# A change to a kernel

A Trainium2 kernel in raw Bass. Each change is traced through the code before it is run; then its result is given, and at the end why.

## The inputs

From the reference program:

~~~python
kernel_name = 'mk_flamingo_gated_d1_seqx_r4_81cfc3'
~~~

The reference program's inputs, by name, type and shape:

~~~text
x: float32 [16, 256, 512]
ctx_2048: float32 [16, 256, 512]
g_xattn: float32 [1]
g_ffn: float32 [1]
L0_xattn_Wi: float32 [1536, 16]
L0_xattn_bi: float32 [16]
L0_xattn_Wf: float32 [1536, 16]
L0_xattn_bf: float32 [16]
L0_xattn_ln_scale: float32 [512]
L0_ffn_input_ids: int32 [4, 256]
L0_ffn_gate_w: float32 [16, 512]
L0_ffn_gate_b: float32 [16]
L0_ffn_W1: float32 [16, 352, 512]
L0_ffn_W3: float32 [16, 352, 512]
L0_ffn_W2: float32 [16, 512, 352]
L0_ffn_Ws1: float32 [352, 512]
L0_ffn_Ws3: float32 [352, 512]
L0_ffn_Ws2: float32 [512, 352]
~~~

## The kernel

This version passes the check below. Parts that the changes do not touch are left out, as marked.

~~~python
from contextlib import ExitStack
import numpy as np
import concourse.bass as bass
from concourse import mybir
F32 = mybir.dt.float32
F32R = mybir.dt.float32r
BF16 = mybir.dt.bfloat16
U32 = mybir.dt.uint32
ACT = mybir.ActivationFunctionType
ALU = mybir.AluOpType
AX = mybir.AxisListType
P = 128
B, S, D = 16, 256, 512
NH, DH = 16, 32
# ... lines 15 to 19 left out
HB = B // 2
# ... lines 21 to 50 left out
def setup_stage(nc, g, d):
    with ExitStack() as ctx:
        a = Pools(nc, ctx)
        wkv = a.sb("wkv", [P, 2, DC, 2 * NH])
        loaded, const, ch = map(a.sem, ("s0_loaded", "s0_const", "s0_chain"))
# ... lines 56 to 93 left out
        def _(dve):
            dve.wait_ge(loaded, 16 * 3)
            nc.vector.tensor_tensor(g.wc[:, :, :], wkv[:, 0, :, :], wkv[:, 1, :, :], ALU.add).then_inc(ch, 1)
def norm_project_stage(nc, g, d, first):
    tag = "g" if first else "r"
    PAIRS = B // 2
    with ExitStack() as ctx:
# ... lines 101 to 110 left out
        chain, var_ready, rs_ready, xn_ready, turned, xt_ready, projected, part_ready, folded, kept = map(
            a.sem, [f"{tag}_{n}" for n in ("chain", "var_ready", "rs_ready", "xn_ready", "turned", "xt_ready",
                                           "projected", "part_ready", "folded", "kept")])
        if first:
# ... lines 115 to 119 left out
            emptied = a.sem("g_emptied")
            later_in = a.sem("g_later_in")
        else:
            emptied = xt_ready
# ... lines 124 to 127 left out
        def run(eng, step, drain, chain=None, per=0):
            for r in range(R0):
                step(0, r, False)
            with eng.Fori(0, LOOPS) as i:
                if chain:
                    chain.enter(i, per)
                for r in range(R0, R0 + 2):
                    step(i, r, False)
                if chain:
                    chain.leave(LOOPS)
# ... lines 138 to 181 left out
        def _(dve):
            ch = Chain(dve, chain)
            def measure(i, r):
# ... lines 185 to 195 left out
                ch.link(nc.vector.tensor_scalar(var[:, s, :], mv[:, s, :, 1], LN_EPS, None, ALU.add))
# ... lines 197 to 226 left out
        def _(pe):
            def turn(i, r):
                p, s = 2 * i + r, r % 2
                pe.wait_ge(xn_ready, p + 1)
                for k in range(2):
                    if r >= 1:
                        pe.wait_ge(emptied, 2 * p + k - 1)
# ... lines 234 to 276 left out
        def _(act):
# ... lines 278 to 280 left out
            def copy(i, r):
                p = 2 * i + r
                for k in range(2):
# ... lines 284 to 288 left out
                    if first:
                        nc.scalar.activation(g.qT_all[:, bass.ds(n * DC, DC), :], psT[k][:, :, :],
                                             ACT.Copy).then_inc(emptied, 1)
# ... lines 292 to 322 left out
def log1p_exp(nc, c, e, log_u, poly, mask):
    nc.vector.tensor_scalar(mask, e, SMALL_E, None, ALU.is_lt)
    c.link(nc.vector.tensor_scalar(poly, e, -0.25, 1.0 / 3.0, ALU.mult, ALU.add))
    c.link(nc.vector.tensor_tensor(poly, poly, e, ALU.mult))
    c.link(nc.vector.scalar_tensor_tensor(out=poly, in0=poly, scalar=0.5, in1=e, op0=ALU.subtract, op1=ALU.mult))
    c.link(nc.vector.scalar_tensor_tensor(out=poly, in0=poly, scalar=1.0, in1=e, op0=ALU.add, op1=ALU.mult))
    c.link(nc.vector.copy_predicated(log_u, mask.bitcast(U32), poly))
def gate_stage(nc, g, d):
    with ExitStack() as ctx:
# ... lines 332 to 343 left out
        chain, abs_ready, e_ready, exps_go, exps, ex_turned, saved = map(
            a.sem, ["gt_" + n for n in ("chain", "abs", "e", "exps_go", "exps", "ex_turned", "saved")])
        parts_ready, tanh_ready, part_made, rest_ready = map(a.sem, ("gt_parts", "gt_tanh", "gt_part_made", "gt_rest"))
# ... lines 347 to 349 left out
        def _(dve):
            c = Chain(dve, chain)
# ... lines 352 to 354 left out
            for k in range(2):
                dve.wait_ge(head_in[k], 16)
                last = nc.vector.tensor_scalar(f[:, k, :], head[:, k, 1, :], g.bias[:, 1:2], None, ALU.add)
# ... lines 358 to 364 left out
            for k in range(2):
                c.link(nc.vector.tensor_tensor_scan(F[:, k, :], ones[:, :], f[:, k, :], 0.0, ALU.mult, ALU.add))
                c.link(nc.vector.scalar_tensor_tensor(out=am[:, k, 0, :], in0=head[:, k, 0, :], scalar=g.bias[:, 0:1],
                                                      in1=F[:, k, :], op0=ALU.add, op1=ALU.subtract))
                c.link(nc.vector.tensor_tensor_scan(M[:, k, :], am[:, k, 0, :], am[:, k, 0, :], -3.0e38, ALU.max, ALU.max))
                nc.vector.tensor_scalar(am[:, k, 1, :], M[:, k, :], -1.0, None, ALU.mult)
                c.link(nc.vector.tensor_tensor(m[:, k, :], F[:, k, :], M[:, k, :], ALU.add))
                nc.vector.sem_inc(exps_go, 1)
                for q in range(3 if k == 1 else 0):
                    src = (am if q == 0 else rest)[:, k, :, :]
                    c.link(nc.vector.tensor_copy(parts[:, k, :, q, :], src))
                    if q < 2:
                        c.link(nc.vector.tensor_tensor(rest[:, k, :, :], src, parts[:, k, :, q, :], ALU.subtract))
            nc.vector.sem_inc(parts_ready, 1)
            for k in range(2):
                dve.wait_ge(ex_turned, k + 1)
                nc.vector.tensor_copy(g.tmE[:, :, k * P:(k + 1) * P], psE[k][:, :, :])
        @block.scalar
        def _(act):
            nc.scalar.activation(g.tanh[:, :], g.branch[:, :], ACT.Tanh).then_inc(tanh_ready, 1)
            act.wait_ge(abs_ready, 1)
            nc.scalar.activation(e[:, :, :], poly[:, :, :], ACT.Exp, scale=-1.0).then_inc(e_ready, 1)
            act.wait_ge(e_ready, 1)
            nc.scalar.activation(lu[:, :, :], e[:, :, :], ACT.Ln, bias=1.0).then_inc(e_ready, 1)
            for k in range(2):
                act.wait_ge(exps_go, k + 1)
                nc.scalar.activation(ex[:, k, 0, :], am[:, k, 0, 0:P], ACT.Exp, bias=am[:, k, 1, P - 1:P])
                nc.scalar.activation(ex[:, k, 1, :], am[:, k, 1, P:S], ACT.Exp, bias=M[:, k, P - 1:P])
                nc.scalar.activation(ex[:, k, 2:4, :].rearrange("p a t -> p (a t)"), m[:, k, :], ACT.Exp,
                                     scale=-1.0).then_inc(exps, 1)
                for q in range(3 if k == 0 else 0):
                    if q > 0:
                        act.wait_ge(rest_ready, q)
                    nc.scalar.activation(parts[:, 0, :, q, :], (am if q == 0 else rest)[:, 0, :, :],
                                         ACT.Copy).then_inc(part_made, 1)
        @block.tensor
        def _(pe):
            for k in range(2):
                pe.wait_ge(exps, k + 1)
                for n, q in enumerate((0, 2, 3)):
                    last = nc.tensor.transpose(psE[k][:, n, :], ex[:, k, q, :], g.ident[:, :])
                last.then_inc(ex_turned, 1)
        @block.gpsimd
        def _(pool):
            nc.gpsimd.memset(g.aml[:, :, :], 1.0)
            nc.gpsimd.memset(g.amr[:, :, :], 1.0)
            for q in range(2):
                pool.wait_ge(part_made, q + 1)
                nc.gpsimd.tensor_tensor(rest[:, 0, :, :], (am if q == 0 else rest)[:, 0, :, :], parts[:, 0, :, q, :],
                                        ALU.subtract).then_inc(rest_ready, 1)
        @block.sync
        def _(sp):
            for k in range(2):
                sp.dma_start(head[:, k, :, :], d.gt.rearrange("w b h t -> (b h) w t")[k * P:(k + 1) * P]).then_inc(head_in[k], 16)
            for k in range(2):
                sp.wait_ge(exps, k + 1)
                sp.dma_start(d.em.rearrange("b h t -> (b h) t")[k * P:(k + 1) * P], ex[:, k, 1, :]).then_inc(saved, 16)
                if k == 0:
                    sp.wait_ge(part_made, 3)
                else:
                    sp.wait_ge(parts_ready, 1)
                for w in range(2):
                    sp.dma_start(d.am[w].rearrange("q b h t -> (b h) q t")[k * P:(k + 1) * P], parts[:, k, w, :, :]).then_inc(saved, 16)
            sp.wait_ge(saved, 96)
def attention_stage(nc, g, d):
    with ExitStack() as ctx:
        a = Pools(nc, ctx)
        kT = [a.sb(f"kT{u}", [P, DC, S]) for u in range(2)]
        qst = [a.sb(f"qst{u}", [P, DC, S]) for u in range(2)]
        ctxs = [a.sb(f"ctxs{u}", [P, 2, D]) for u in range(2)]
        emb = a.sb("emb", [P, DC, P])
        qsc = a.sb("qsc", [P, DC, P])
        kkw = a.sb("kkw", [P, NH, DH])
        vals = a.sb("vals", [P, 2, NH, DH])
        aml, amr = g.aml, g.amr
        dec = [a.sb(f"dec{c}", [P, 4, 4, P]) for c in range(2)]
        state = a.sb("state", [P, DC, 4, DH])
        back_w = a.sb("back_w", [P, 4, DH + 1])
        outT = a.sb("outT", [P, DC, P])
        numc = [a.sb(f"numc{c}", [P, NH, DH]) for c in range(2)]
        sq = a.sb("sq", [P, NH, DH])
        sm = a.sb("sm", [P, 2, 5, NH])
        psQ = a.ps("psQ", [P, 4, 512])
# ... lines 448 to 457 stand in the diff
        kT_in = [a.sem(f"at_kT_in{u}") for u in range(2)]
        q_in = [a.sem(f"at_q_in{u}") for u in range(2)]
        am_in = [a.sem(f"at_am_in{c}") for c in range(2)]
        block = ctx.enter_context(nc.Block())
# ... lines 462 to 477 stand in the diff
            with eng.Fori(0, LOOPS) as i:
                if chain_obj:
                    chain_obj.enter(i, per)
                for r in range(R0, R0 + RPL):
                    step(i, r, False)
                if chain_obj:
                    chain_obj.leave(LOOPS)
            step(LOOPS, R0, True)
            drain(LOOPS, R0)
        def batch(i, r):
            return 2 * i + r // 2
        @block.sync
        def _(sp):
            def load_keys(b, u):
                sp.dma_start(kT[u][:, :, :], d.ctxT[bass.ds(b, 1)].rearrange("b (c p) t -> p (b c) t", p=P)).then_inc(kT_in[u], 16)
                sp.dma_start(qst[u][:, :, :], g.qT_all[:, bass.ds(b * DC, DC), :]).then_inc(q_in[u], 16)
            def load_ctx(b, u):
                sp.dma_start(ctxs[u][:, :, :], d.ctx[bass.ds(b, 1)].rearrange("b (c p) d -> p (b c) d", p=P)).then_inc(ctx_in[u], 16)
            def load_em(b):
                for k in range(4):
                    src = d.em[bass.ds(b, 1)].rearrange("b (g k) t -> k b g t", k=4)[k]
                    sp.dma_start(emb[32 * k:32 * k + 32, :, :], src.broadcast_to([32, DC, P])).then_inc(em_in, 16)
            def load_decay(b, c):
                lo = 32 * c
                sp.dma_start(aml[lo + 3:lo + 6, :, :], d.am[0][:, bass.ds(b, 1), :, c * P:(c + 1) * P].rearrange(
                    "q b h t -> q (b h) t")).then_inc(am_in[c], 16)
                sp.dma_start(amr[lo:lo + 3, :, :], d.am[1][:, bass.ds(b, 1), :, c * P:(c + 1) * P].rearrange(
                    "q b h t -> q (b h) t")).then_inc(am_in[c], 16)
            def decays_done(n):
                i, r = (0, n) if n < R0 else divmod(n - R0, RPL)
                return uses(i, r if n < R0 else r + R0, LAST2 + 1) + 1
            load_decay(0, 0)
            load_keys(0, 0)
            load_ctx(0, 0)
            load_decay(0, 1)
            load_em(0)
            load_ctx(1, 1)
            for b in range(1, B):
                if b >= 2:
                    sp.wait_ge(qk_done, 2 * b - 2)
                    sp.wait_ge(qsc_ready, b - 1)
                load_keys(b, b % 2)
                sp.wait_ge(filled, decays_done(2 * b - 2))
                load_decay(b, 0)
                sp.wait_ge(qsc_ready, b)
                load_em(b)
                if b + 1 < B:
                    sp.wait_ge(v_ready, 2 * b)
                    sp.wait_ge(kk_ready, b)
                    load_ctx(b + 1, (b + 1) % 2)
                sp.wait_ge(filled, decays_done(2 * b - 1))
                load_decay(b, 1)
        @block.tensor
        def _(pe):
            def ring_free(use):
                pe.wait_ge(emptied, use - 1)
            def decay(i, r, k, out):
                c = r % 2
                if k == 0:
                    pe.wait_ge(am_in[c], 64 * i + 32 * (r // 2 + 1))
                for gg in range(4):
                    h = 4 * gg + k
                    nc.tensor.matmul(out[:, gg * P:(gg + 1) * P], aml[32 * c:32 * c + 6, h, :], amr[32 * c:32 * c + 6, h, :],
                                     start=(gg == 0), stop=(gg == 3), skip_group_check=True)
                nc.tensor.matmul(out[:, :], g.identb[:, :], g.causal[:, :, :].rearrange("p a t -> p (a t)"), start=False,
                                 stop=True, skip_group_check=True).then_inc(filled, 1)
            def queries(i, r):
                n, u, c = 4 * i + r, (r // 2) % 2, r % 2
                if c == 0:
                    pe.wait_ge(kT_in[u], 16 * i + 16 * (r // 4 + 1))
                    pe.wait_ge(q_in[u], 16 * i + 16 * (r // 4 + 1))
                if r >= 1:
                    pe.wait_ge(c_done, 4 * n)
                for gg in range(4):
                    for k in range(4):
                        last = nc.tensor.matmul(psQ[:, k, gg * P:(gg + 1) * P], kT[u][32 * k:32 * k + 32, gg, c * P:(c + 1) * P],
                                                qst[u][32 * k:32 * k + 32, gg, c * P:(c + 1) * P], start=True, stop=True)
                last.then_inc(qk_done, 1)
            def values(i, r, out):
                b, c = batch(i, r), r % 2
                if c == 1:
                    pe.wait_ge(qsc_ready, b + 1)
                    for gg in range(4):
                        last = nc.tensor.matmul(out[:, gg * P:(gg + 1) * P], state[:, gg, :, :].rearrange("p h d -> p (h d)"),
                                                qsc[:, gg, :], start=(gg == 0), stop=False, skip_group_check=True)
                    last.then_inc(inter_done, 1)
                pe.wait_ge(v_ready, 2 * b + c + 1)
                for gg in range(4):
                    for k in range(4):
                        last = nc.tensor.matmul(out[32 * k:32 * k + 32, gg * P:(gg + 1) * P], vals[:, c, 4 * gg + k, :],
                                                dec[c][:, k, gg, :], start=(c == 0 and gg == 0), stop=True,
                                                skip_group_check=True)
                last.then_inc(filled, 1)
            def gather_state(i, r, out):
                b = batch(i, r)
                pe.wait_ge(kk_ready, b + 1)
                pe.wait_ge(v_ready, 2 * b + 1)
                for gg in range(4):
                    for k in range(4):
                        h = 4 * gg + k
                        last = nc.tensor.matmul(out[32 * k:32 * k + 32, gg * DH:(gg + 1) * DH], kkw[:, h, :],
                                                vals[:, 0, h, :], start=True, stop=True)
                last.then_inc(filled, 1)
            def back(i, r, out_use):
                n = 4 * i + r
                pe.wait_ge(emptied, out_use + 1)
                if r >= 1:
                    pe.wait_ge(o_taken, n)
                for gg in range(4):
                    at = (gg % 2) * 132
                    last = nc.tensor.matmul(psO[:, gg // 2, at:at + 132], outT[:, gg, :],
                                            back_w[:, :, :].rearrange("p k e -> p (k e)"), start=True, stop=True)
                last.then_inc(back_done, 1)
            def step(i, r, is_last):
                use = lambda j: uses(i, r, j)
                queries(i, r)
                for k in range(2):
                    ring_free(use(LAST2 + k))
                    decay(i, r, 2 + k, bank(r, LAST2 + k))
# ... lines 597 to 606 stand in the diff
                if r >= 1:
                    back(i, r - 1, use(OUT))
                if not is_last:
                    ring_free(use(next2(r) + 1))
# ... lines 611 to 619 stand in the diff
            run(pe, None, 0, step, drain)
        @block.scalar
        def _(act):
            def exps(r, k, use, src):
                act.wait_ge(filled, use + 1)
                nc.scalar.activation(dec[r % 2][:, k, :, :].rearrange("p a t -> p (a t)"), src[:, :],
                                     ACT.Exp).then_inc(emptied, 1)
            def keep_output(use, src):
                act.wait_ge(filled, use + 1)
                nc.scalar.activation(outT[:, :, :].rearrange("p c t -> p (c t)"), src[:, :], ACT.Copy).then_inc(emptied, 1)
            def keep_state(use, src):
                act.wait_ge(filled, use + 1)
                for k in range(4):
                    last = nc.scalar.activation(state[32 * k:32 * k + 32, :, k, :],
                                                src[32 * k:32 * k + 32, 0:DC * DH].rearrange("p (g e) -> p g e", e=DH),
                                                ACT.Copy, scale=SCALE)
                last.then_inc(emptied, 1)
            def square(i, r):
                n = 4 * i + r
                act.wait_ge(back_done, n + 1)
                if r >= 1:
                    act.wait_ge(red_done, n)
                o = psO[:, :, 0:264].rearrange("p a (h e) -> p a h e", e=DH + 1)[:, :, :, 0:DH]
                nc.scalar.activation(sq[:, :, :].rearrange("p (a h) d -> p a h d", a=2), o, ACT.Square).then_inc(sq_ready, 1)
            def step(i, r, is_last):
                use = lambda j: uses(i, r, j)
                for k in range(2):
# ... lines 647 to 662 stand in the diff
            act.wait_ge(state_zero, 1)
            run(act, None, 0, step, drain)
        @block.vector
        def _(dve):
            c_ = Chain(dve, chain)
            def tm(kind, i, r):
                return g.tmE[:, kind, bass.ds(batch(i, r) * NH, NH)].rearrange("p (a h) -> p a h", a=2)
            def weigh(i, r, k, use):
                n, c = 4 * i + r, r % 2
                dve.wait_ge(emptied, use + 1)
                if k == 0:
                    dve.wait_ge(qk_done, n + 1)
                dk = dec[c][:, k, :, :].rearrange("p a t -> p (a t)")
                nc.vector.scalar_tensor_tensor(out=dk, in0=psQ[:, k, :], scalar=SCALE, in1=dk,
                                               op0=ALU.mult, op1=ALU.mult).then_inc(c_done, 1)
            def take(i, r):
# ... lines 679 to 684 stand in the diff
                nc.vector.tensor_tensor(numc[c][:, :, :].rearrange("p (a h) d -> p a h d", a=2), o[:, :, :, 0:DH],
                                        g.coef[:, :].rearrange("p (a h d) -> p a h d", a=2, d=DH), ALU.mult)
                c_.link(nc.vector.scalar_tensor_tensor(out=half(0), in0=total, scalar=-1.0, in1=tm(1 + c, i, r),
                                                       op0=ALU.mult, op1=ALU.max))
                c_.link(nc.vector.tensor_tensor(half(1), total, half(0), ALU.max))
                nc.vector.sem_inc(o_taken, 1)
                c_.link(nc.vector.tensor_scalar(v[:, 1, :], v[:, 1, :], CELL_EPS, None, ALU.add))
                nc.vector.scalar_tensor_tensor(out=v[:, 2, :], in0=v[:, 1, :], scalar=CELL_EPS, in1=v[:, 1, :],
                                               op0=ALU.mult, op1=ALU.mult)
                c_.link(nc.vector.tensor_reduce(v[:, 3, :], sq[:, :, :], AX.X, ALU.add))
                nc.vector.sem_inc(red_done, 1)
                nc.vector.scalar_tensor_tensor(out=v[:, 4, :], in0=v[:, 3, :], scalar=1.0 / DH, in1=v[:, 2, :],
                                               op0=ALU.mult, op1=ALU.add).then_inc(ve_ready, 1)
            def residual(i, r):
# ... lines 699 to 705 stand in the diff
                    return uses(i, r, LAST2 + k - 2)
                return uses(i, r - 1, next2(r - 1) + k) if r > 0 else k
# ... lines 708 to 720 stand in the diff
        def _(pool):
            c_ = Chain(pool, pch)
            c_.link(nc.gpsimd.memset(back_w[:, :, :], -1.0 / DH))
            for pattern, base, sign, compare, fill in (
                    ([[-DH, 4], [-1, DH + 1]], 0, 1, ALU.not_equal, 1.0 - 1.0 / DH),
                    ([[-DH, 4], [0, DH + 1]], 0, 1, ALU.is_ge, 0.0),
                    ([[DH, 4], [0, DH + 1]], DH - 2, -1, ALU.is_ge, 0.0)):
                c_.link(nc.gpsimd.affine_select(out=back_w[:, :, :], in_=back_w[:, :, :], compare_op=compare, fill=fill,
                                                base=base, pattern=pattern, channel_multiplier=sign))
            c_.link(nc.gpsimd.memset(back_w[:, :, DH:DH + 1], 0.0))
            nc.gpsimd.affine_select(out=back_w[:, :, DH:DH + 1], in_=back_w[:, :, DH:DH + 1], compare_op=ALU.not_equal,
                                    fill=1.0, base=1 - DH, pattern=[[-DH, 4], [0, 1]],
                                    channel_multiplier=1).then_inc(weights_set, 1)
            c_.link(nc.gpsimd.memset(vals[:, :, :, DH - 1:DH], 1.0))
            def keys(i, r):
# ... lines 736 to 748 stand in the diff
                b, u = batch(i, r), (r // 2) % 2
                pool.wait_ge(q_in[u], 16 * i + 16 * (r // 4 + 1))
                pool.wait_ge(em_in, 128 * i + 64 * (r // 2 + 1))
                if r >= 2:
                    pool.wait_ge(inter_done, b)
                nc.gpsimd.tensor_tensor(qsc[:, :, :], qst[u][:, :, P:S], emb[:, :, :], ALU.mult).then_inc(qsc_ready, 1)
            def normalise(i, r):
                n = 4 * i + r
                v = sm[:, r % 2]
                pool.wait_ge(ve_ready, n + 1)
                c_.link(nc.gpsimd.tensor_tensor(v[:, 4, :], v[:, 4, :], g.neghalf[:, 0:NH], ALU.pow))
                nc.gpsimd.tensor_tensor(numc[r % 2][:, :, :], numc[r % 2][:, :, :],
                                        v[:, 4, :].rearrange("p (h o) -> p h o", o=1).broadcast_to([P, NH, DH]),
                                        ALU.mult).then_inc(t_ready, 1)
# ... lines 763 to 776 stand in the diff
        a = Pools(nc, ctx)
        ab, e, lu, mask, sp, score, sel, tmp, pos = [a.sb("rt_" + n, [P, NT, E]) for n in
                                                     ("ab", "e", "lu", "mask", "sp", "score", "sel", "tmp", "pos")]
        oh = a.sb("rt_oh", [P, 2, NT, E])
        chosen = a.sb("rt_chosen", [P, NT, E], BF16)
        tot, keep, upto = [a.sb("rt_" + n, [P, E, NT]) for n in ("tot", "keep", "upto")]
        top = a.sb("rt_top", [P, NT, 8])
        topi = a.sb("rt_topi", [P, NT, 8], U32)
        idx, gk, pk, ok, slot = [a.sb("rt_" + n, [P, 2, NT]) for n in ("idx", "gk", "pk", "ok", "slot")]
        den = a.sb("rt_den", [P, NT])
        ps_before = a.ps("rt_before", [P, NT, E])
        ps_total = a.ps("rt_total", [P, NT, E])
        chain, abs_ready, e_ready, sp_ready, score_ready, chosen_ready, counted = map(
            a.sem, ["rt_" + n for n in ("chain", "abs", "e_ready", "sp_ready", "score_ready", "chosen_ready", "counted")])
        w_high, gk_ready, pool_chain = a.sem("rt_w_high"), a.sem("rt_gk"), a.sem("rt_pool")
        picked = a.sb("rt_picked", [P, 2, NT, E])
        w_pieces = [(g.raw13[:, c, :], g.w13[0][:, c, :], g.w13[1][:, c, :]) for c in range(DC)]
        w_pieces += [(g.raw2[:, 0:FC - 1, :], g.w2[0][:, 0:FC - 1, :], g.w2[1][:, 0:FC - 1, :]),
                     tuple(w[0:FLAST, FC - 1, :] for w in (g.raw2, g.w2[0], g.w2[1]))]
        block = ctx.enter_context(nc.Block())
        @block.gpsimd
        def _(pool):
            for n, (whole, high, low) in enumerate(w_pieces):
                pool.wait_ge(w_high, n + 1)
                nc.gpsimd.tensor_tensor(low, whole, high.bitcast(F32), ALU.subtract)
            c = Chain(pool, pool_chain)
            pool.wait_ge(chosen_ready, 1)
            every = score[:, :, :].rearrange("p (o t) e -> p o t e", o=1).broadcast_to([P, 2, NT, E])
            c.link(nc.gpsimd.tensor_tensor(picked[:, :, :, :], every, oh[:, :, :, :], ALU.mult))
            n = E // 2
            while n > 1:
                c.link(nc.gpsimd.tensor_tensor(picked[:, :, :, 0:n], picked[:, :, :, 0:n], picked[:, :, :, n:2 * n], ALU.add))
                n //= 2
            nc.gpsimd.tensor_tensor(gk[:, :, :], picked[:, :, :, 0], picked[:, :, :, 1], ALU.add).then_inc(gk_ready, 1)
        @block.vector
        def _(dve):
            c = Chain(dve, chain)
            l = g.logits[:, :, :]
            nc.vector.scalar_tensor_tensor(out=ab[:, :, :], in0=l, scalar=-1.0, in1=l, op0=ALU.mult,
                                           op1=ALU.max).then_inc(abs_ready, 1)
            dve.wait_ge(e_ready, 2)
            log1p_exp(nc, c, e[:, :, :], lu[:, :, :], ab[:, :, :], mask[:, :, :])
            nc.vector.scalar_tensor_tensor(out=sp[:, :, :], in0=l, scalar=0.0, in1=lu[:, :, :], op0=ALU.max,
                                           op1=ALU.add).then_inc(sp_ready, 1)
            dve.wait_ge(score_ready, 1)
            bias = g.gate_b[:, :].rearrange("p (o e) -> p o e", o=1).broadcast_to([P, NT, E])
            c.link(nc.vector.tensor_tensor(sel[:, :, :], score[:, :, :], bias, ALU.add))
            for t in range(NT):
                last = nc.vector.max(top[:, t, :], sel[:, t, :])
            c.link(last)
            for t in range(NT):
                last = nc.vector.max_index(topi[:, t, :], top[:, t, :], sel[:, t, :])
            c.link(last)
            ids = g.eiota[:, :].rearrange("p (o e) -> p o e", o=1).broadcast_to([P, NT, E])
            for k in range(2):
                c.link(nc.vector.tensor_copy(idx[:, k, :], topi[:, :, k]))
                mine = idx[:, k, :].rearrange("p (t o) -> p t o", o=1).broadcast_to([P, NT, E])
                c.link(nc.vector.tensor_tensor(oh[:, k, :, :], ids, mine, ALU.is_equal))
            nc.vector.tensor_tensor(chosen[:, :, :], oh[:, 0, :, :], oh[:, 1, :, :], ALU.add).then_inc(chosen_ready, 1)
            c.link(nc.vector.memset(keep[:, :, :], 1.0))
            c.link(nc.vector.memset(keep[:, :, 0:1], 0.0))
            dve.wait_ge(counted, 1)
            c.link(nc.vector.tensor_copy(tot[:, :, :], ps_total[:, :, :].rearrange("p t e -> p e t")))
            flat = lambda x: x[:, :, :].rearrange("p e t -> p (e t)")
            c.link(nc.vector.tensor_tensor_scan(flat(upto), flat(keep), flat(tot), 0.0, ALU.mult, ALU.add))
            c.link(nc.vector.tensor_tensor(upto[:, :, :], upto[:, :, :], tot[:, :, :], ALU.subtract))
            c.link(nc.vector.tensor_tensor(pos[:, :, :], upto[:, :, :].rearrange("p e t -> p t e"), ps_before[:, :, :], ALU.add))
            for k in range(2):
                c.link(nc.vector.tensor_tensor(tmp[:, :, :], pos[:, :, :], oh[:, k, :, :], ALU.mult))
                c.link(nc.vector.tensor_reduce(pk[:, k, :], tmp[:, :, :], AX.X, ALU.add))
            c.link(nc.vector.tensor_scalar(ok[:, :, :], pk[:, :, :], float(CAP), None, ALU.is_lt))
            dve.wait_ge(gk_ready, 1)
            c.link(nc.vector.tensor_tensor(den[:, :], gk[:, 0, :], gk[:, 1, :], ALU.add))
            c.link(nc.vector.reciprocal(den[:, :], den[:, :]))
            c.link(nc.vector.tensor_tensor(gk[:, :, :], gk[:, :, :],
                                           den[:, :].rearrange("p (o t) -> p o t", o=1).broadcast_to([P, 2, NT]), ALU.mult))
            c.link(nc.vector.scalar_tensor_tensor(out=g.weight[:, :, :], in0=gk[:, :, :], scalar=g.tanh[:, 1:2],
                                                  in1=ok[:, :, :], op0=ALU.mult, op1=ALU.mult))
            c.link(nc.vector.scalar_tensor_tensor(out=slot[:, :, :], in0=idx[:, :, :], scalar=float(CAP), in1=pk[:, :, :],
                                                  op0=ALU.mult, op1=ALU.add))
            c.link(nc.vector.tensor_scalar(ok[:, :, :], ok[:, :, :], -NOWHERE, NOWHERE, ALU.mult, ALU.add))
            c.link(nc.vector.tensor_tensor(slot[:, :, :], slot[:, :, :], ok[:, :, :], ALU.add))
# ... lines 859 to 911 left out
def ffn_part(nc, g, d, b, a, kind, prev):
    shared, sending, collecting = kind != "experts", kind == "send", kind == "collect"
    COUNT = HB if shared else E
    FIRST = HB if collecting else 0
# ... lines 916 to 927 left out
    names += ["idx_ready", "hold", "chain", "done"] if collecting else []
# ... lines 929 to 939 left out
    def run(eng, step, chain=None, per=0):
        for r in range(R0):
            step(0, r, False)
        with eng.Fori(0, LOOPS) as i:
            if chain:
                chain.enter(i, per)
            for r in range(R0, R0 + 2):
                step(i, r, False)
            if chain:
                chain.leave(LOOPS)
# ... lines 950 to 960 left out
    def sync(sp, finish):
# ... lines 962 to 982 left out
        if shared:
            if sending:
                load_weights(sp, g, d, 0)
            if collecting:
# ... lines 987 to 990 left out
                def step(i, r, is_last):
                    q = 2 * i + r
                    if r >= 2:
                        leave(q + (FIRST - 2), 1, 2 * q - 1)
# ... lines 995 to 997 left out
                leave(q + (FIRST - 2), 1, 2 * q - 1)
                leave(q + (FIRST - 1), 1, 2 * q)
# ... lines 1000 to 1030 left out
    def tensor(pe, finish):
# ... lines 1032 to 1068 left out
        def back(i, r):
            q = 2 * i + r
            w, h = w2[wslot(r)], hs[r % 2]
            pe.wait_ge(s["hl_ready"], 3 * q + 3)
            if collecting:
                pe.wait_ge(s["wl2"], 2)
                pe.wait_ge(s["wh2"], 2)
            elif not sending:
                pe.wait_ge(s["wl2"], 2 * q + 2)
                pe.wait_ge(s["wh2"], 2 * q + 2)
            for j in range(2):
                if r >= 1:
                    pe.wait_ge(s["y_taken" if shared else "y_staged"], 2 * q - 1 + j)
                elif prev:
                    pe.wait_ge(prev.s["y_taken" if prev.shared else "y_staged"], 2 * prev.COUNT - 1 + j)
                for k in range(FC):
                    n = rows[k]
                    for p, (hp, wp) in enumerate(((0, 0), (0, 1), (1, 0))):
                        last = nc.tensor.matmul(psY[j][:, :], h[hp][0:n, k, j * P:(j + 1) * P], w[wp][0:n, k, :],
                                                start=(k == 0 and p == 0), stop=(k == FC - 1 and p == 2))
                last.then_inc(s["y_done"], 1)
# ... lines 1090 to 1094 left out
        def step(i, r, is_last):
# ... lines 1096 to 1100 left out
            if r >= 1:
                back(i, r - 1)
        run(pe, step)
        return lambda: back(END[0], END[1] - 1)
# ... lines 1105 to 1160 left out
    def vector(dve, finish):
        ch = Chain(dve, s["chain"]) if collecting else None
# ... lines 1163 to 1166 left out
        def fetch(i, r):
# ... lines 1168 to 1172 left out
            for j in range(2):
                last = normed(xrows[r % 2][:, j, :], 2 * q + (2 * FIRST + j))
# ... lines 1175 to 1197 left out
        def add(i, r):
            q = 2 * i + r
            for j in range(2):
                dve.wait_ge(s["y_done"], 2 * q + j + 1)
                x = row(2 * q + (2 * FIRST + j))
                nc.vector.scalar_tensor_tensor(out=x, in0=psY[j][:, :], scalar=g.tanh[:, 1:2], in1=x, op0=ALU.mult,
                                               op1=ALU.add).then_inc(s["y_taken"], 1)
# ... lines 1205 to 1213 left out
        def collect(b, k, n):
            dve.wait_ge(got_in[k], 64 * n)
            for e in range(2):
                for j in range(2):
                    x = row(2 * b + j)
                    last = nc.vector.scalar_tensor_tensor(out=x, in0=got[k][:, e, j, :],
                                                          scalar=g.weight[:, e, bass.ds(2 * b + j, 1)], in1=x,
                                                          op0=ALU.mult, op1=ALU.add)
# ... lines 1222 to 1224 left out
        if collecting:
            index(0, 0)
            index(FIRST, 1)
# ... lines 1228 to 1233 left out
        def step(i, r, is_last):
# ... lines 1235 to 1237 left out
            if collecting and r >= 2:
                dve.wait_ge(s["y_taken"], 2 * q - 2)
                collect(q + (FIRST - 2), 1, q - 1)
                index(q + (FIRST - 1), 1)
# ... lines 1242 to 1262 left out
            if collecting:
                collect(q, 0, q + 1)
                index(q + FIRST if is_last else q + 1, 0)
# ... lines 1266 to 1269 left out
            if shared and r >= 1:
                add(i, r - 1)
        def drain():
            i, r = END
            q = 2 * i + r
            if shared:
                add(i, r - 1)
            if collecting:
                dve.wait_ge(s["y_taken"], 2 * q)
                collect(q + (FIRST - 2), 1, q - 1)
                collect(q + (FIRST - 1), 0, q + 1)
# ... lines 1281 to 1344 left out
        send.after = experts
# ... lines 1346 to 1382 left out
            before = a.sb("before", [P, P], BF16)
# ... lines 1384 to 1464 left out
~~~

## The check

Each version is built for the chip and then run in the instruction-level simulator with its race detector on. The run must end, and the outputs must be finite and agree with the reference within bounds. A version can fail by a data race, a semaphore race, a deadlock, NaN or inf, wrong values, a read of memory that it has not written, or a refusal by the build. The simulator fills memory that was never written with NaN and refuses most reads of bytes that still belong to an earlier tile.

## Change 1, to the kernel above

~~~diff
--- before.py
+++ after.py
@@ -448,10 +448,10 @@
         ring = [a.ps(f"ring{k}", [P, 512]) for k in range(2)]
         psO = a.ps("psO", [P, 2, 512])
         (filled, emptied, v_ready, qk_done, c_done, inter_done, back_done, sq_ready, o_taken, red_done, ve_ready,
-         t_ready, kk_ready, qsc_ready, state_zero, weights_set, chain, pch) = map(
+         x_done, t_ready, kk_ready, qsc_ready, state_zero, weights_set, chain, pch) = map(
             a.sem, ["at_" + n for n in (
                 "filled", "emptied", "v_ready", "qk_done", "c_done", "inter_done", "back_done", "sq_ready", "o_taken",
-                "red_done", "ve_ready", "t_ready", "kk_ready", "qsc_ready", "state_zero", "weights_set", "chain",
+                "red_done", "ve_ready", "x_done", "t_ready", "kk_ready", "qsc_ready", "state_zero", "weights_set", "chain",
                 "pool")])
         ctx_in = [a.sem(f"at_ctx_in{u}") for u in range(2)]
         em_in = a.sem("at_em_in")
@@ -462,16 +462,14 @@
         R0, RPL, LOOPS = 3, 4, 7
         assert R0 + RPL * LOOPS + 1 == NT
         USES = 22
-        FIRST = (2, 7, 12, 18, 23, 29, 34)
+        FIRST = (2, 6, 12, 17, 23, 28, 34)
         LAST2, OUT, STATE = 0, 2, 3
         def next2(r):
-            return 4 - r % 2 if r > 0 else 3
+            return 3 + r % 2 if r > 0 else 2
         def bank(r, j):
             return ring[(FIRST[r] + j) % 2]
         def uses(i, r, j):
             return USES * i + FIRST[r] + j
-        def state_use(i, r):
-            return uses(i, r, STATE if r > 0 else STATE - 1)
         def run(eng, chain_obj, per, step, drain):
             for r in range(R0):
                 step(0, r, False)
@@ -597,10 +595,9 @@
                 if r >= 1:
                     ring_free(use(OUT))
                     values(i, r - 1, bank(r, OUT))
-                if r % 2 == 0:
-                    j = STATE if r > 0 else STATE - 1
-                    ring_free(use(j))
-                    gather_state(i, r, bank(r, j))
+                if r % 2 == 1:
+                    ring_free(use(STATE))
+                    gather_state(i, r, bank(r, STATE))
                 if not is_last:
                     ring_free(use(next2(r)))
                     decay(i, r + 1, 0, bank(r, next2(r)))
@@ -611,9 +608,9 @@
                     decay(i, r + 1, 1, bank(r, next2(r) + 1))
             def drain(i, r):
                 pe.wait_ge(c_done, 4 * NT)
-                ring_free(uses(i, r, OUT + 1))
-                values(i, r, bank(r, OUT + 1))
-                back(i, r, uses(i, r, OUT + 1))
+                ring_free(uses(i, r, STATE + 1))
+                values(i, r, bank(r, STATE + 1))
+                back(i, r, uses(i, r, STATE + 1))
             for k in range(2):
                 decay(0, 0, k, ring[k])
             pe.wait_ge(weights_set, 1)
@@ -647,16 +644,15 @@
                     exps(r, 2 + k, use(LAST2 + k), bank(r, LAST2 + k))
                 if r >= 1:
                     keep_output(use(OUT), bank(r, OUT))
-                if r % 2 == 0:
-                    j = STATE if r > 0 else STATE - 1
-                    keep_state(use(j), bank(r, j))
+                if r % 2 == 1:
+                    keep_state(use(STATE), bank(r, STATE))
                 if not is_last:
                     for k in range(2):
                         exps(r + 1, k, use(next2(r) + k), bank(r, next2(r) + k))
                 if r >= 1:
                     square(i, r - 1)
             def drain(i, r):
-                keep_output(uses(i, r, OUT + 1), bank(r, OUT + 1))
+                keep_output(uses(i, r, STATE + 1), bank(r, STATE + 1))
                 square(i, r)
             for k in range(2):
                 exps(0, k, k, ring[k])
@@ -679,6 +675,8 @@
                 n, c = 4 * i + r, r % 2
                 v = sm[:, r % 2]
                 dve.wait_ge(sq_ready, n + 1)
+                if r >= 2:
+                    dve.wait_ge(x_done, n - 1)
                 o = psO[:, :, 0:264].rearrange("p a (h e) -> p a h e", e=DH + 1)
                 total = o[:, :, :, DH]
                 half = lambda k: v[:, k, :].rearrange("p (a h) -> p a h", a=2)
@@ -699,7 +697,8 @@
                 n = 4 * i + r
                 dve.wait_ge(t_ready, n + 1)
                 x = g.xres[:, bass.ds(n, 1), :].rearrange("p a d -> p (a d)")
-                nc.vector.tensor_tensor(x, x, numc[r % 2][:, :, :].rearrange("p h d -> p (h d)"), ALU.add)
+                nc.vector.tensor_tensor(x, x, numc[r % 2][:, :, :].rearrange("p h d -> p (h d)"),
+                                        ALU.add).then_inc(x_done, 1)
             nc.vector.memset(state[:, :, :, :], 0.0).then_inc(state_zero, 1)
             def decay_use(i, r, k):
                 if k >= 2:
@@ -708,13 +707,13 @@
             def step(i, r, is_last):
                 for k in range(4):
                     weigh(i, r, k, decay_use(i, r, k))
+                if r >= 1:
+                    take(i, r - 1)
                 if r >= 2:
                     residual(i, r - 2)
-                if r >= 1:
-                    take(i, r - 1)
             def drain(i, r):
+                take(i, r)
                 residual(i, r - 1)
-                take(i, r)
                 residual(i, r)
             run(dve, c_, 4 * 4, step, drain)
         @block.gpsimd
@@ -736,13 +735,15 @@
                 b, u = batch(i, r), (r // 2) % 2
                 pool.wait_ge(ctx_in[u], 16 * i + 16 * (r // 4 + 1))
                 if r >= 2:
-                    pool.wait_ge(emptied, state_use(i, r - 2) + 1)
+                    pool.wait_ge(filled, uses(i, r - 1, STATE) + 1)
                 kw = g.tmE[:, 0, bass.ds(b * NH, NH)].rearrange("p (h o) -> p h o", o=1).broadcast_to([P, NH, DH])
                 nc.gpsimd.tensor_tensor(kkw[:, :, :], ctxs[u][:, 0, :].rearrange("p (h d) -> p h d", d=DH), kw,
                                         ALU.mult).then_inc(kk_ready, 1)
             def lift_values(i, r, c):
                 b, u = batch(i, r), (r // 2) % 2
                 v = ctxs[u][:, c, :].rearrange("p (h d) -> p h d", d=DH)
+                if c == 1 and r >= 2:
+                    pool.wait_ge(filled, uses(i, r, OUT) + 1)
                 nc.gpsimd.tensor_tensor(vals[:, c, :, 0:DH - 1], v[:, :, 0:DH - 1],
                                         v[:, :, DH - 1:DH].broadcast_to([P, NH, DH - 1]), ALU.subtract).then_inc(v_ready, 1)
             def scale_queries(i, r):
@@ -763,14 +764,14 @@
             keys(0, 0)
             lift_values(0, 0, 0)
             def step(i, r, is_last):
-                if r >= 1:
-                    normalise(i, r - 1)
                 if r % 2 == 0:
                     lift_values(i, r, 1)
                     scale_queries(i, r)
                 elif not is_last:
                     keys(i, r + 1)
                     lift_values(i, r + 1, 0)
+                if r >= 1:
+                    normalise(i, r - 1)
             run(pool, c_, 4, step, normalise)
 def routing_stage(nc, g, d):
     with ExitStack() as ctx:
~~~

### Trace

1. The diff, hunk by hunk.
- Semaphores: `x_done` is added to both the name list and the target list, in the same position.
- Ring tables: `FIRST` becomes (2, 6, 12, 17, 23, 28, 34), `next2` becomes 3 + r%2 (2 at r = 0), and `state_use` is removed.
- PE step: `gather_state` moves from even r to odd r, at `use(STATE)`.
- PE drain: `values` and `back` move from use OUT+1 to use STATE+1.
- ACT: `keep_state` moves to odd r, and the drain's `keep_output` moves to STATE+1.
- DVE: `take` waits on `x_done`, `residual` increments it, and `take` now precedes `residual`.
- Pool: the waits in `keys` and `lift_values` change to `filled`, and `normalise` moves to the end of the step.

2. Do the ring numbers still tile? Each step uses LAST2 (2), OUT if r ≥ 1, STATE if r is odd, then two next uses unless it is last.
- r=0: 2,3,4,5.
- r=1: 6,7,8 (OUT),9 (STATE),10,11.
- r=2: 12,13,14,15,16.
- r=3: 17 to 22, with OUT 19 and STATE 20.
- r=4: 23 to 27.
- r=5: 28 to 33.
- r=6: 34 to 38.

The next trip's r=3 begins at 22+17 = 39, as required. 22 is even, so bank parity repeats each trip. The last step is (7,3), n=31, with uses 171,172, OUT 173, STATE 174. The drain uses 154+21 = 175. The table is consistent, and the PE and ACT orders agree.

3. What do the counters mean? Every use gets one `filled` from PE and one `emptied` from ACT, so use u has been emptied when `emptied` ≥ u+1. `ring_free(use)` waits `emptied >= use - 1`, so it only guarantees uses 0 to use−2. The immediately preceding use may still be in flight, in the other bank.

4. Pool waits. `keys(i, r)` waits `filled >= uses(i, r-1, STATE) + 1`. From step 1 it is `keys(0,2)`: filled ≥ 10, the gather of step 1. From step 3 it is `keys(0,4)`: filled ≥ 21. That gather is the last reader of the old `kkw`. `vals[:, 0]` is read by `values` at OUT and by that gather, both of which precede that increment in PE order, and matmuls complete in program order according to the Trainium skill's page on TensorE. `lift_values` with c=1 waits for OUT of the same even step, which is the previous batch's c=1 `values`: at r=2, filled ≥ 15. Both overwrites are ordered.

5. DVE and `x_done`. `take(n)` waits `x_done >= n - 1`, that is, residuals 0 to n−2. In step N the DVE runs `take(N-1)` and then `residual(N-2)`; `take(N-1)` needs residuals up to N−3, issued in step N−1. At N=3: `take(2)` needs x_done ≥ 1, and `residual(0)` ran in step 2. In the drain, `take(31)` needs 30, and step 31 issued `residual(29)`, the thirtieth. The wait closes the reuse of `numc` and `sm`: residual n−2 waited on `t_ready`, which follows `normalise(n-2)`.

6. Can the new orders form a cycle? Pool step N may wait for PE's OUT or STATE of step N, and only then runs `normalise(N-1)`. PE step N needs `c_done` 4N (weighs of step N−1), `o_taken` N−1 (from `take(N-2)` in DVE step N−1) and ring slots from ACT. `take(N-2)` needs residuals up to N−4, hence `normalise(N-4)` from Pool step N−3. ACT's `square(N-1)` needs `red_done` N−1, again from `take(N-2)`. `gather_state` at step 2b+1 needs `kk_ready` b+1, issued in Pool step 2b−1 after gather b−1. Each dependency goes to an earlier point. SP's waits on `qsc_ready` b and `v_ready` 2b need Pool step 2b−2 only, while the loads they precede are needed later. No cycle is found.

7. Is `state` written before it is read, mid-loop? `keep_state` for batch b runs in step 2b+1, and `values` for c=1 of batch b runs in step 2b+2. For batch 0: gather at use 9; `values` at use 14 after `ring_free(14)`, emptied ≥ 13. That includes use 9, released by `last.then_inc(emptied, 1)`. For a middle trip at r=4: state at use 20, OUT at use 25, emptied ≥ 24, which covers 20. The two next uses and two LAST2 uses between them provide the distance. In the other direction, `keep_state` waits for a `filled` that follows the old state reads in PE order. All full steps are safe.

8. The last batch has no such distance. At (7,3), batch(7,3)=15, PE issues `gather_state` at use 174. Since `is_last` is true, no next decays follow. The drain then issues `ring_free(175)`, so PE needs emptied ≥ 174, meaning uses 0 to 173. `keep_state` for use 174 is the increment that makes emptied 175, so it is not required.
Then `values(7,3)` has c=1 and reads `state[:, gg, :, :]` as the stationary operand.

9. Does another wait on PE cover it? Between the gather and that read there are these:
- `back(i, r - 1, use(OUT))`: emptied ≥ 174, and `o_taken` ≥ 30, which comes from takes 0 to 29.
- `pe.wait_ge(c_done, 4 * NT)`: c_done ≥ 128, set by the weighs of step 31, whose latest ring wait is emptied ≥ 173 (LAST2+1 is use 172).
- `pe.wait_ge(qsc_ready, b + 1)`: qsc_ready ≥ 16, from Pool's `scale_queries` in step 30, which depends on `inter_done` 15 and loads.

None depends on `keep_state(174)`. The wait on `v_ready` comes after the state matmuls and concerns Pool. PE's own order only puts the gather matmul before the read; the four ACT copies run on another queue. The Trainium skill's overview says the engines run in parallel and synchronise only through semaphores.

10. Before the change, batch 15's state was kept in step 30, and later uses in step 31 put it behind the drain's wait. Moving the gather to step 31 while keeping a distance-one ring wait removes that cover. The accesses overlap exactly: ACT writes all of `state` in four 32-partition copies, and PE reads all of it. If PE wins, it multiplies batch 14's state, which is finite.

11. Other new accesses: the drain's ring bank at use 175 was last used at 173, which is emptied, so no PSUM bank conflict arises. No new operand changes dtype or memory, so no build refusal is suggested.

12. Weighing: waits, ring numbers and buffer reuse hold through step 31. The one open pair is ACT's `keep_state` write against PE's drain read of `state` for batch 15. It is unordered on every schedule, so the race detector should report it ahead of any comparison of values. The forecast is a data race.

Verdict before the run: it fails with a data race (chance of passing: 4 in 100).

### Result

The version failed with a data race.

~~~text
RaceCondition: Single-core race (core 0)
READ(state) without proper synchronization with prior op WRITE(state) which is Activation instruction #336, but this READ is only synchronized with Activation instructions through #335.
Prior Instruction I-2467 : ACT Activation wait:S[at_filled]>=175 out=[dt.float32@state_set:[[512, 32], [128, 4], [1, 32]]] in=[dt.float32@ring0_set:[[512, 32], [1, 128]], 0, 0.1767766952966369, 0] func=ActivationFunctionType.Copy 
Current Instruction I-2261 :  PE Matmult wait:S[at_qsc_ready]>=16 out=[dt.float32@ring1_set:[[512, 128], [1, 128]]] in=[dt.float32@qsc_set:[[512, 128], [1, 128]], dt.float32@state_set:[[512, 128], [1, 128]]] start_tensor_calc=True stop_tensor_calc=False tile_size=(128, 128) tile_position=(0, 0) 
~~~

## Trying a fix

Steps 8 and 9 found it: the Activation waiting for `at_filled` >= 175 is `keep_state` at use 174; the Matmult waiting for `at_qsc_ready` >= 16 is the drain's first `state` read. PE must wait for `emptied` >= 175, which `ring_free(175)` leaves at 174.

~~~diff
--- before.py
+++ after.py
@@ -609,5 +609,5 @@
             def drain(i, r):
                 pe.wait_ge(c_done, 4 * NT)
-                ring_free(uses(i, r, STATE + 1))
+                pe.wait_ge(emptied, uses(i, r, STATE + 1))
                 values(i, r, bank(r, STATE + 1))
                 back(i, r, uses(i, r, STATE + 1))
~~~

The drain now waits for `emptied` >= 175, the increment on the last of the four `keep_state` copies, and this also frees the ring bank. ACT issues that copy before `square(i, r - 1)` and needs only the gather at use 174, already issued, so no cycle arises. Full steps keep several uses between the copy and the read. The remaining risk is a second fault hidden in the reordered `take`, `residual` or Pool work; none was found on recounting. Chance of passing: 90 in 100.

The patched version passed the check.

The run confirms that the race on `state` is gone and that the check finds no second fault behind it; the patched version was not run on a chip. The patch cures the fault: PE now waits for the copy it reads. It adds no order that the data does not need, and every part of the change stays. No other read of `state` needs mending, since in full steps `ring_free(use(OUT))` already covers the previous step's state use.

## Why change 1 failed

The rule that decides the case is that PE may read `state` only after a wait that counts ACT's copy or can pass only once that copy is done. It comes from the code's counts, and from the Trainium skill's overview, which states that engines synchronise only through semaphores. Before the change the gather stood at even r, so batch 15's state was kept in step 30 and the drain's wait covered it. A chip would be exposed too: PE could read batch 14's state or a mixture (not run).

The trace in hindsight. The forecast was right, by the real cause, and steps 8 and 9 decided it. Recounted, `c_done` 128, `o_taken` 30, the LAST2 + 1 use 172 and use 175 for the drain all hold. Step 10 is wrong in one clause: `keep_state` does not write all of `state`. It writes only the blocks `state[32 * k:32 * k + 32, :, k, :]`, a quarter of it, and the rest keeps the zeros of the `memset`. PE reads all of it, so the accesses overlap in those blocks only, which is enough for the race. Step 1 is loose on `lift_values`: its `filled` wait is added, not changed. The patched version keeps the `FIRST` table, the `filled` waits in Pool, the `x_done` order and the moved `normalise`, so its pass settles, in the simulator, the cycle doubt of step 6 and the bank and operand doubts of step 11. Which value the failing version's output would take was not run.

To carry over. When a producer moves closer to its consumer in a ring whose free-wait asks only for `use - 1`, recount the last step, where the skipped uses that supplied the distance are gone. A wait that frees a bank does not show that the neighbouring use's other output has been written.
